# A change to a kernel

A Trainium2 kernel in Tile for eight cores. Each change is traced through the code before it is run; then its result is given, and at the end why.

## The inputs

From the reference program:

~~~python
kernel_name = 'mk_seq_preln_d1_jaxref_r4_4bebd8'
~~~

The reference program's inputs, by name, type and shape, before any split over the cores:

~~~text
L0_attn_x: bfloat16 [4, 2048, 256]
L0_attn_Wq: bfloat16 [256, 128]
L0_attn_bq: bfloat16 [128]
L0_attn_Wk: bfloat16 [256, 128]
L0_attn_bk: bfloat16 [128]
L0_attn_Wv: bfloat16 [256, 128]
L0_attn_bv: bfloat16 [128]
L0_attn_Wa: bfloat16 [256, 1]
L0_attn_ba: bfloat16 [1]
L0_attn_Wb: bfloat16 [256, 1]
L0_attn_bb: bfloat16 [1]
L0_attn_Wg: bfloat16 [256, 128]
L0_attn_bg: bfloat16 [128]
L0_attn_Wo: bfloat16 [128, 256]
L0_attn_bo: bfloat16 [256]
L0_ffn_gamma_x: bfloat16 [256]
L0_ffn_gamma_slot: bfloat16 [256]
L0_ffn_slot_embeds: bfloat16 [8, 128, 256]
L0_ffn_w1: bfloat16 [256, 1024]
L0_ffn_w2: bfloat16 [1024, 256]
~~~

## The kernel

This version passes the check below. Parts that the changes do not touch are left out, as marked.

~~~python
import numpy as np
import ml_dtypes
import concourse.bass as bass
import concourse.tile as tile
from concourse import mybir
from concourse.libnrt import PhysicalAddress, get_dma_mask_from_physical, logical_to_physical_core_id
F32 = mybir.dt.float32
BF = mybir.dt.bfloat16
ACT = mybir.ActivationFunctionType
ALU = mybir.AluOpType
AX = mybir.AxisListType
PIECES = [[0], [1], [2], [3], [4], [5], [6], [7]]
RG = [list(range(8))]
HEAD = 78.0
ZMIN = 1e-33
CORES = ("core_a", "core_b", "hbm")
def input_shard_spec():
    return {
        "L0_attn_x": (("core_a", "core_b"), "hbm", None),
        "L0_ffn_slot_embeds": (CORES, None, None),
    }
def _constants():
    i = np.arange(128)
    ident = (i[:, None] == i[None, :]).astype(np.float32)
    ms = []
    for l in range(6):
        m = 1 << l
        bs, bt = i[:, None] // m, i[None, :] // m
        ms.append(-((bs % 2 == 0) & (bt == bs + 1)).astype(np.float32))
    return np.concatenate([ident] + ms, axis=1).astype(ml_dtypes.bfloat16)
def kernel(tc: tile.TileContext, ins: dict, outs: list) -> None:
    nc = tc.nc
    out = outs[0]
    P = 128
    NT = 8
    x = ins["L0_attn_x"]
    W = {k: ins["L0_attn_W" + k] for k in "qkvabgo"}
# ... lines 38 to 40 left out
    odd = nc.inline_tensor(
        np.tile((np.arange(8) % 2).astype(np.float32)[:, None], (1, 128)), name="oddcore"
    )
    with tc.sbuf_pool(name="sb", bufs=1) as sb:
        ps_cm = tc.psum_pool(name="ps", bufs=1)
        ps, n1, n2 = ps_cm.__enter__(), 4, 2
        def one():
            return ps.tile([P, 512], F32, name="one", tag="one", bufs=n1)
        def oneb():
            return ps.tile([P, 1024], BF, name="oneb", tag="one", bufs=n1)
        def two():
            return ps.tile([P, 1024], F32, name="two", tag="two", bufs=n2)
        def twob():
            return ps.tile([P, 2048], BF, name="twob", tag="two", bufs=n2)
        v4 = lambda p_: p_[:, 0:512].rearrange("p (j t) -> p j t", t=P)
        G = [slice(0, 4), slice(4, 8)]
        xs = sb.tile([P, NT, 256], BF, name="xs")
# ... lines 58 to 61 left out
        consts = sb.tile([P, 7, P], BF, name="consts")
        cr = cst[:, :].rearrange("p (l t) -> p l t", l=7)
        wq = sb.tile([P, 2, P], BF, name="wq")
        wg = sb.tile([P, 2, P], BF, name="wg")
        wkv = sb.tile([P, 2, 256], BF, name="wkv")
        wab = sb.tile([P, 2, 2], BF, name="wab")
        wo = sb.tile([P, 256], BF, name="wo")
        se = sb.tile([P, 256], BF, name="se")
        w1 = sb.tile([P, 2, 1024], BF, name="w1")
        w2 = sb.tile([P, 8, 256], BF, name="w2")
        bkv = sb.tile([1, 256], BF, name="bkv")
        bo = sb.tile([1, 256], BF, name="bo")
        bob = sb.tile([P, 256], BF, name="bob")
        bcb = sb.tile([P, 4], BF, name="bcb")
        gam = sb.tile([P, 2, 2], BF, name="gam")
        hodd = sb.tile([P, 1], F32, name="hodd")
        row = lambda h: h.rearrange("(a n) -> a n", a=1)
        wr = lambda k: W[k].rearrange("(k p) c -> p k c", p=P)
        nc.sync.dma_start(out=consts[:, 0, :], in_=cr[:, 0, :])
        nc.sync.dma_start(out=wab[:, :, 0:1], in_=wr("a"))
        nc.sync.dma_start(out=wkv[:, :, 0:128], in_=wr("k"))
        nc.scalar.dma_start(out=wab[:, :, 1:2], in_=wr("b"))
        nc.sync.dma_start(out=wkv[:, :, 128:256], in_=wr("v"))
        nc.gpsimd.dma_start(out=bcb[:, 2:3], in_=row(b_["a"]).to_broadcast([P, 1]))
        nc.gpsimd.dma_start(out=bkv[0:1, 0:128], in_=row(b_["k"]))
        nc.gpsimd.dma_start(out=bkv[0:1, 128:256], in_=row(b_["v"]))
        nc.gpsimd.dma_start(out=bcb[:, 3:4], in_=row(b_["b"]).to_broadcast([P, 1]))
        nc.gpsimd.dma_start(out=bcb[:, 0:1], in_=b_["q"].rearrange("(p n) -> p n", n=1))
        nc.gpsimd.dma_start(out=bcb[:, 1:2], in_=b_["g"].rearrange("(p n) -> p n", n=1))
        nc.sync.dma_start(out=wq[:], in_=wr("q"))
        nc.sync.dma_start(out=wg[:], in_=wr("g"))
        nc.sync.dma_start(out=se[:], in_=ins["L0_ffn_slot_embeds"].rearrange("a p d -> (a p) d"))
        nc.sync.dma_start(out=consts[:, 1:7, :], in_=cr[:, 1:7, :])
        nc.sync.dma_start(out=gam[:, 0, :], in_=ins["L0_ffn_gamma_x"].rearrange("(k p) -> p k", p=P))
# ... lines 96 to 100 left out
        nc.sync.dma_start(out=w2[:], in_=ins["L0_ffn_w2"].rearrange("(k p) h -> p k h", p=P))
        ident = consts[:, 0, :]
        at_cm = tc.sbuf_pool(name="at", bufs=1)
        at = at_cm.__enter__()
        ones = sb.tile([1, P], BF, name="ones")
        nc.vector.memset(ones[:], 1.0)
        mhalf = sb.tile([P, NT], F32, name="mhalf")
        nc.vector.memset(mhalf[:], -0.5)
        warm = sb.tile([P, 512], BF, name="warm")
        nc.vector.memset(warm[:], 0.0)
        def heat(n):
            pw = one()
            for _ in range(n):
                nc.tensor.matmul(pw[:], warm[:, 0:P], warm[:], start=True, stop=True)
        Xs = [None] + [at.tile([P, NT, P], BF, name=f"X{l}") for l in range(1, 7)]
        for l in range(1, 6):
            nc.vector.memset(Xs[l][:].bitcast(F32), 0.0)
        heat(22)
        pin = tc.keep_in_program_order
        order = tc.manual_schedule(engines={mybir.EngineType.DVE, mybir.EngineType.Activation, mybir.EngineType.Pool})
        order.__enter__()
        def rpow(o, i, c, op):
            nc.gpsimd.tensor_scalar(o, i, c, None, op)
            nc.gpsimd.tensor_tensor(o, o, mhalf[:, 0:o.shape[1]], ALU.pow)
        ia = at.tile([P, NT, P], BF, name="ia")
        nc.scalar.copy(out=ia[:], in_=ident.unsqueeze(1).to_broadcast([P, NT, P]))
        nc.scalar.preload_act_table_set("sigmoid_and_others")
        st = at.tile([P, NT, 6], F32, name="st1")
        mv = at.tile([P, NT, 2], F32, name="mv1")
        rstd = at.tile([P, NT], F32, name="rstd1")
        nmr = at.tile([P, NT], F32, name="nmr1")
        xn = at.tile([P, NT, 256], BF, name="xn")
        xnT = at.tile([P, 2, NT, P], BF, name="xnT")
        bc = sb.tile([P, 4], F32, name="bc")
        for g in range(2):
            sl = G[g]
            for j in range(4 * g, 4 * g + 4):
                nc.vector.bn_stats(out=st[:, j, :], in_=xs[:, j, :])
            for j in range(4 * g, 4 * g + 4):
                nc.vector.bn_aggr(out=mv[:, j, :], in_=st[:, j, :])
            rpow(rstd[:, sl], mv[:, sl, 1], 1e-5, ALU.add)
        ptx = [[None, None], [None, None]]
        def xnt(g, k):
            e = nc.vector.tensor_copy if k == 0 else nc.scalar.copy
            e(out=xnT[:, k, G[g], :], in_=v4(ptx[g][k]))
        for g in range(2):
            sl = G[g]
            nc.vector.scalar_tensor_tensor(nmr[:, sl], mv[:, sl, 0], -1.0, rstd[:, sl], ALU.mult, ALU.mult)
            for j in range(4 * g, 4 * g + 4):
                if j % 4 != 1:
                    if j == 7:
                        xnt(0, 0)
                    nc.vector.tensor_scalar(xn[:, j, :], xs[:, j, :], mv[:, j, 0:1], rstd[:, j:j + 1],
                                            ALU.subtract, ALU.mult)
                else:
                    nc.scalar.activation(xn[:, j, :], xs[:, j, :], ACT.Identity, bias=nmr[:, j:j + 1], scale=rstd[:, j:j + 1])
            for k in range(2):
                ptx[g][k] = oneb()
                for j in range(4 * g, 4 * g + 4):
                    nc.tensor.transpose(ptx[g][k][:, (j % 4) * P:(j % 4 + 1) * P], xn[:, j, k * P:(k + 1) * P], ident)
        xnt(0, 1)
        xnt(1, 0)
        xnt(1, 1)
        nc.vector.tensor_copy(out=bc[:], in_=bcb[:])
        qT = at.tile([P, NT, P], BF, name="qT")
        gT = at.tile([P, NT, P], BF, name="gT")
        arow = at.tile([P, NT, P], F32, name="arow")
        brw = at.tile([P, NT, P], BF, name="brw")
        bcol = at.tile([P, NT], F32, name="bcol")
        a0b = at.tile([1, NT], BF, name="a0b")
        D = at.tile([P, NT, P], BF, name="D")
        Db = at.tile([P, NT, P], BF, name="Db")
        kn = at.tile([P, NT, P], BF, name="kn")
        bv_bk = at.tile([P, NT, 256], BF, name="bvbk")
        kss = at.tile([P, NT], F32, name="kss")
        kri = at.tile([P, NT], F32, name="kri")
        kjunk = at.tile([P, P], BF, name="kjunk")
        qg = at.tile([P, NT, P], BF, name="qg")
        nbg = at.tile([P, NT], F32, name="nbg")
        gC = at.tile([P, NT], F32, name="gC")
        dcol = at.tile([P, NT], F32, name="dcol")
        dk = at.tile([P, NT, P], BF, name="dk")
        gI = at.tile([P, NT, P], BF, name="gI")
        knT = at.tile([P, NT, P], BF, name="knT")
        B = at.tile([P, NT, P], BF, name="B")
        Bl = [at.tile([P, NT, P], BF, name=f"B{l}") for l in range(6)]
        T = at.tile([P, NT, P], BF, name="T")
        R = at.tile([P, NT, P], BF, name="R")
        wm = at.tile([P, 2], F32, name="wm")
        sej = at.tile([P, 256], F32, name="sej")
        xsc = at.tile([P, NT, 256], BF, name="xsc")
        woc = at.tile([P, 256], BF, name="woc")
        seT = sb.tile([P, 2, P], BF, name="seT")
        ssq = at.tile([P, 2], F32, name="ssq")
        sen = at.tile([P, 256], BF, name="sen")
        gcol = at.tile([P, 2], F32, name="gcol")
        gxc = sb.tile([P, 2], F32, name="gxc")
        SL = at.tile([P, 2, 5, P], BF, name="SL")
        MN = at.tile([P, 2, 5, 2, P], BF, name="MN")
        bc4 = lambda c, sl: c[:, sl].unsqueeze(2).to_broadcast([P, 4, P])
        fl = lambda t: t.rearrange("p j t -> p (j t)")
        mk = lambda l: consts[:, 1 + l, :].unsqueeze(1).to_broadcast([P, 4, P])
        def proj(g, kind):
            pp = one()
            for k in range(2):
                if kind in "ab":
                    lhs = wab[:, k, "ab".index(kind):"ab".index(kind) + 1].to_broadcast([P, P])
                else:
                    lhs = (wq if kind == "q" else wg)[:, k, :]
                nc.tensor.matmul(pp[:], lhs, xnT[:, k, G[g], :], start=(k == 0), stop=(k == 1))
            return pp
        def alpha(g):
            sl = G[g]
            pa = proj(g, "a")
            nc.scalar.activation(arow[:, sl, :], v4(pa), ACT.Sigmoid, bias=bc[:, 2:3])
            nc.vector.tensor_copy(out=a0b[0:1, sl], in_=arow[0:1, sl, 0])
            nc.vector.memset(arow[:, sl, 0:1], 0.0)
            nc.vector.tensor_tensor_scan(fl(D[:, sl, :]), fl(arow[:, sl, :]), fl(ia[:, sl, :]), 0.0, ALU.mult, ALU.add)
        pkv = []
        def kv(g):
            pk = two()
            for j in range(4 * g, 4 * g + 4):
                o = pk[:, (j % 4) * 256:(j % 4 + 1) * 256]
                nc.tensor.matmul(o, ones[:], bkv[:], start=True, stop=False)
                for k in range(2):
                    nc.tensor.matmul(o, xnT[:, k, j, :], wkv[:, k, :], start=False, stop=(k == 1))
            pkv.append(pk[:].rearrange("p (j t) -> p j t", t=256))
        def norms(g):
            for j in range(4 * g, 4 * g + 4):
                nc.scalar.activation(kjunk[:], pkv[g][:, j % 4, 0:P], ACT.Square, accum_out=kss[:, j:j + 1])
            rpow(kri[:, G[g]], kss[:, G[g]], 1e-24, ALU.max)
        def keys(g):
            nc.vector.tensor_mul(kn[:, G[g], :], pkv[g][:, :, 0:P], bc4(kri, G[g]))
            pt = oneb()
            for j in range(4 * g, 4 * g + 4):
                nc.tensor.transpose(pt[:, (j % 4) * P:(j % 4 + 1) * P], kn[:, j, :], ident)
            return pt
        def keys_t(g, pt):
            nc.vector.tensor_copy(out=knT[:, G[g], :], in_=v4(pt))
            pb2 = one()
            for j in range(4 * g, 4 * g + 4):
                nc.tensor.matmul(pb2[:, (j % 4) * P:(j % 4 + 1) * P], knT[:, j, :], knT[:, j, :], start=True, stop=True)
            return pb2
        def beta(g):
            pb = proj(g, "b")
            nc.scalar.activation(brw[:, G[g], :], v4(pb), ACT.Sigmoid, bias=bc[:, 3:4])
        def gram(g, pb2):
            sl = G[g]
            nc.vector.tensor_mul(B[:, sl, :], v4(pb2), Db[:, sl, :])
            nc.vector.tensor_mul(Bl[0][:, sl, :], B[:, sl, :], mk(0))
            pt = one()
            nc.tensor.matmul(pt[:], ident, ia[:, sl, :], start=True, stop=False)
            for j in range(4 * g, 4 * g + 4):
                nc.tensor.matmul(pt[:, (j % 4) * P:(j % 4 + 1) * P], Bl[0][:, j, :], ident, start=False, stop=(j % 4 == 3))
            nc.vector.tensor_mul(Bl[1][:, sl, :], B[:, sl, :], mk(1))
            nc.vector.tensor_add(R[:, sl, :], ia[:, sl, :], Bl[0][:, sl, :])
            nc.gpsimd.tensor_mul(Bl[3][:, sl, :], B[:, sl, :], mk(3))
            return pt
        alpha(0)
        kv(0)
        alpha(1)
        kv(1)
        norms(0)
        norms(1)
        beta(0)
        beta(1)
        nc.vector.tensor_copy(out=dcol[:], in_=D[:, :, P - 1])
        t0 = keys(0)
        nc.vector.tensor_mul(Db[:, G[0], :], D[:, G[0], :], brw[:, G[0], :])
        p0 = keys_t(0, t0)
        t1 = keys(1)
        nc.vector.tensor_mul(Db[:, G[1], :], D[:, G[1], :], brw[:, G[1], :])
        pz = one()
        for j in range(NT):
            for k in range(2):
                nc.tensor.matmul(pz[:, j:j + 1], xnT[:, k, j, :], wab[:, k, 1:2], start=(k == 0), stop=(k == 1))
        nc.scalar.activation(bcol[:], pz[:, 0:NT], ACT.Sigmoid, bias=bc[:, 3:4])
        for j in range(NT):
            nc.scalar.activation(bv_bk[:, j, 0:P], pkv[j // 4][:, j % 4, P:256], ACT.Copy, scale=bcol[:, j:j + 1])
        nc.scalar.activation(sej[:], se[:], ACT.Square, accum_out=ssq[:, 0:1])
        pt0 = gram(0, p0)
        nc.scalar.copy(out=T[:, G[0], :], in_=v4(pt0))
        p1 = keys_t(1, t1)
        pt1 = gram(1, p1)
        for l in range(4, 6):
            for g in range(2):
                nc.gpsimd.tensor_mul(Bl[l][:, G[g], :], B[:, G[g], :], mk(l))
        rpow(ssq[:, 1:2], ssq[:, 0:1], 1e-24, ALU.max)
        for g in range(2):
            nc.gpsimd.tensor_mul(dk[:, G[g], :], kn[:, G[g], :], bc4(dcol, G[g]))
        for g in range(2):
            nc.vector.tensor_mul(Bl[2][:, G[g], :], B[:, G[g], :], mk(2))
        pg, pgv = [], []
        def gamma():
            pc = one()
            for j in range(NT):
                nc.tensor.matmul(pc[:, j:j + 1], D[0:1, j, :], a0b[0:1, j:j + 1], start=True, stop=True)
            nc.vector.scalar_tensor_tensor(nbg[:], pc[:, 0:NT], -1.0, bcol[:], ALU.mult, ALU.mult)
            pg.append(two())
            for j in range(NT):
                nc.tensor.matmul(pg[0][:, j * P:(j + 1) * P], a0b[0:1, j:j + 1].to_broadcast([1, P]), D[0:1, j, :], start=True, stop=True)
            pgv.append(pg[0][:].rearrange("p (j t) -> p j t", t=P))
            nc.vector.tensor_copy(out=gC[:], in_=pgv[0][:, :, P - 1])
        def bk(js):
            for j in js:
                nc.vector.tensor_scalar(bv_bk[:, j, P:256], kn[:, j, :], nbg[:, j:j + 1], None, ALU.mult)
        pqg = {}
        def qgate(kind, g):
            w, dst, f, c_ = (wq, qT, ACT.Identity, 0) if kind == "q" else (wg, gT, ACT.Sigmoid, 1)
            if g == 0:
                pqg[kind] = two()
                for h in range(2):
                    for k in range(2):
                        nc.tensor.matmul(pqg[kind][:, 512 * h:512 * h + 512], w[:, k, :], xnT[:, k, G[h], :], start=(k == 0), stop=(k == 1))
            nc.scalar.activation(dst[:, G[g], :], v4(pqg[kind][:, 512 * g:512 * g + 512]), f, bias=bc[:, c_:c_ + 1])
            if kind == "q":
                nc.vector.tensor_mul(qg[:, G[g], :], qT[:, G[g], :], pgv[0][:, G[g], :])
        def slot_embeds():
            nc.vector.tensor_scalar(sen[:], se[:], ssq[:, 1:2], None, ALU.mult)
            nc.vector.tensor_copy(out=gxc[:], in_=gam[:, 0, :])
            nc.vector.scalar_tensor_tensor(gcol[:], gam[:, 0, :], 16.0, gam[:, 1, :], ALU.mult, ALU.mult)
            pt = oneb()
            for k in range(2):
                nc.tensor.transpose(pt[:, k * P:(k + 1) * P], sen[:, k * P:(k + 1) * P], ident)
            for k in range(2):
                nc.vector.tensor_scalar(seT[:, k, :], pt[:, k * P:(k + 1) * P], gcol[:, k:k + 1], None, ALU.mult)
        def centre(which):
            src, dst = (wo, woc) if which == 0 else (bob, bob)
            nc.scalar.activation(sej[:], src[:], ACT.Copy, scale=-1.0 / 256, accum_out=wm[:, which:which + 1])
            nc.gpsimd.tensor_scalar(dst[:], src[:], wm[:, which:which + 1], None, ALU.add)
        def state_init():
            for g in range(2):
                nc.gpsimd.tensor_mul(gI[:, G[g], :], ia[:, G[g], :], bc4(gC, G[g]))
            nc.gpsimd.memset(SL[:, :, 0, :], 0.0)
            for h in range(2):
                nc.gpsimd.tensor_copy(out=MN[:, h, 0, :, :], in_=ia[:, 0:2, :])
            nc.gpsimd.dma_start(out=hodd[:], in_=odd[bass.ds(pid, 1), :].rearrange("a p -> p a"))
        side = {
            1: [gamma, lambda: bk(range(0, 4))],
            2: [state_init, lambda: bk(range(4, 8)), lambda: qgate("q", 0)],
            3: [lambda: qgate("q", 1), slot_embeds],
            4: [lambda: qgate("g", 0), lambda: centre(0)],
            5: [lambda: qgate("g", 1), lambda: centre(1)],
        }
        for l in range(1, 7):
            m = 1 << l
            X = Xs[l]
            def cols(t, j0, j1, par):
                v = t[:, j0:j1, :].rearrange("p j (n two m) -> p (j n) two m", two=2, m=m)
                return v[:, :, par, :]
            def pv(p_):
                return p_[:, 0:256].rearrange("p (n m) -> p n m", m=m)
            def pj(p_, j):
                n = 64 // m
                return pv(p_)[:, (j % 4) * n:(j % 4 + 1) * n, :]
            if l < 6:
                for g in range(2):
                    if l == 1 and g == 1:
                        nc.scalar.copy(out=T[:, G[1], :], in_=v4(pt1))
                    px = one()
                    for j in range(4 * g, 4 * g + 4):
                        nc.tensor.matmul(pj(px, j), Bl[l][:, j, :], cols(T, j, j + 1, 0), start=True, stop=True)
                    nc.scalar.copy(out=cols(X, 4 * g, 4 * g + 4, 0), in_=pv(px))
                for g in range(2):
                    js = range(4 * g, 4 * g + 4)
                    pr = one()
                    for j in js:
                        nc.tensor.matmul(pj(pr, j), X[:, j, :], cols(R, j, j + 1, 1), start=True, stop=True)
                    ptt = one()
                    nc.tensor.matmul(pv(ptt), ident, cols(T, 4 * g, 4 * g + 4, 0), start=True, stop=False)
                    for j in js:
                        nc.tensor.matmul(pj(ptt, j), R[:, j, :], cols(X, j, j + 1, 0), start=False, stop=(j % 4 == 3))
                    nc.scalar.copy(out=cols(T, 4 * g, 4 * g + 4, 0), in_=pv(ptt))
                    nc.vector.tensor_add(cols(R, 4 * g, 4 * g + 4, 1), cols(R, 4 * g, 4 * g + 4, 1), pv(pr))
                for f in side[l]:
                    f()
            else:
                H = slice(64, 128)
                for g in range(2):
                    px = one()
                    for j in range(4 * g, 4 * g + 4):
                        nc.tensor.matmul(px[H, (j % 4) * 64:(j % 4 + 1) * 64], B[0:64, j, H], T[0:64, j, 0:64], start=True, stop=True)
                    nc.scalar.activation(X[H, G[g], 0:64], px[H, 0:256].rearrange("p (j t) -> p j t", t=64), ACT.Copy, scale=-1.0)
                for g in range(2):
                    pr = one()
                    for j in range(4 * g, 4 * g + 4):
                        nc.tensor.matmul(pr[0:64, (j % 4) * 64:(j % 4 + 1) * 64], X[H, j, 0:64], R[H, j, H], start=True, stop=True)
                    nc.vector.tensor_copy(out=R[0:64, G[g], H], in_=pr[0:64, 0:256].rearrange("p (j t) -> p j t", t=64))
        order.__exit__(None, None, None)
        seTall = sb.tile([P, 8, 2, P], BF, name="seTall")
        with tc.collective(replica_groups=RG, shared_outs=[seTall[:]], sems=1) as cc:
            (r,) = cc.sems
            inc = cc.remote_dma_broadcast_einops(seTall[:], seT[:], remote_sem=r, repeat="R p k f -> S p R k f")
            cc.wait_inc(r, inc, acquire=[seTall[:]])
        uw = at.tile([P, NT, 256], BF, name="uw")
        nwT = at.tile([P, NT, P], BF, name="nwT")
        Pm = at.tile([P, NT, P], BF, name="Pm")
        for h in (0, 2, 1, 3):
            pu = one()
            for jj in range(2):
                j = 2 * h + jj
                nc.tensor.matmul(pu[:, jj * 256:(jj + 1) * 256], R[:, j, :], bv_bk[:, j, :], start=True, stop=True)
            e = nc.scalar.copy if h in (0, 1) else nc.vector.tensor_copy
            e(out=uw[:, 2 * h:2 * h + 2, :], in_=pu[:].rearrange("p (j t) -> p j t", t=256))
        for h in (0, 2, 1, 3):
            pp = one()
            s2 = slice(2 * h, 2 * h + 2)
            nc.tensor.matmul(pp[:, 0:256], ident, gI[:, s2, :], start=True, stop=False)
            for jj in range(2):
                j = 2 * h + jj
                nc.tensor.matmul(pp[:, jj * P:(jj + 1) * P], uw[:, j, P:256], dk[:, j, :], start=False, stop=(jj == 1))
            e = nc.vector.tensor_copy if h in (0, 1) else nc.scalar.copy
            e(out=Pm[:, s2, :], in_=pp[:, 0:256].rearrange("p (j t) -> p j t", t=P))
        Ssend = at.tile([P, P], BF, name="Ssend")
        for c in range(4):
            for h in range(2):
                j = 4 * h + c
                pz = one()
                if c < 3:
                    nc.tensor.matmul(pz[:, P:256], Pm[:, j, :], MN[:, h, c, 0, :], start=True, stop=True)
                nc.tensor.matmul(pz[:, 256:384], MN[:, h, c, 0, :], Pm[:, j, :], start=True, stop=True)
                if c < 3:
                    nc.scalar.copy(out=MN[:, h, c + 1, :, :], in_=pz[:, P:384].rearrange("p (a t) -> p a t", t=P))
                else:
                    nc.scalar.copy(out=MN[:, h, 4, 1, :], in_=pz[:, 256:384])
                ps_ = one()
                nc.tensor.matmul(ps_[:, 0:P], dk[:, j, :], uw[:, j, 0:P], start=True, stop=(c == 0))
                if c > 0:
                    nc.tensor.matmul(ps_[:, 0:P], Pm[:, j, :], SL[:, h, c, :], start=False, stop=not (c == 3 and h == 1))
                if c == 3 and h == 1:
                    nc.tensor.matmul(ps_[:, 0:P], MN[:, 1, 4, 1, :], SL[:, 0, 4, :], start=False, stop=True)
                    nc.vector.tensor_copy(out=Ssend[:], in_=ps_[:, 0:P])
                else:
                    nc.vector.tensor_copy(out=SL[:, h, c + 1, :], in_=ps_[:, 0:P])
        Sall = at.tile([P, 8, P], BF, name="Sall")
        sin = at.tile([P, P], BF, name="sin")
        S4 = at.tile([P, P], BF, name="S4")
        with tc.collective(replica_groups=RG, shared_outs=[Sall[:]], sems=1) as cc:
            (r,) = cc.sems
            inc = cc.remote_dma_broadcast_einops(Sall[:], Ssend[:], remote_sem=r, repeat="R p f -> S p R f")
            cc.wait_inc(r, inc, acquire=[Sall[:]])
        pw = two()
        for g in range(2):
            for j in range(4 * g, 4 * g + 4):
                nc.tensor.matmul(pw[:, j * P:(j + 1) * P], bv_bk[:, j, P:256], R[:, j, :], start=True, stop=True)
            e = nc.vector.tensor_copy if g == 0 else nc.scalar.copy
            e(out=nwT[:, G[g], :], in_=v4(pw[:, 512 * g:512 * g + 512]))
        V1 = at.tile([P, NT, P], BF, name="V1")
        S0 = at.tile([P, NT, P], BF, name="S0")
        UT = at.tile([P, NT, P], BF, name="UT")
        PT = at.tile([P, NT, P], BF, name="PT")
        oT = sb.tile([P, NT, P], BF, name="oT")
        pv1 = two()
        for g in range(2):
            for c in range(4):
                j = 4 * g + c
                nc.tensor.matmul(pv1[:, j * P:(j + 1) * P], MN[:, g, c, 0, :], nwT[:, j, :], start=True, stop=True)
            e = nc.vector.tensor_copy if g == 0 else nc.scalar.copy
            e(out=V1[:, G[g], :], in_=v4(pv1[:, 512 * g:512 * g + 512]))
        pus, pss = two(), two()
        for g in range(2):
            for c in range(4):
                j = 4 * g + c
                nc.tensor.matmul(pus[:, j * P:(j + 1) * P], bv_bk[:, j, 0:P], R[:, j, :], start=(c == 0), stop=False)
                nc.tensor.matmul(pus[:, j * P:(j + 1) * P], SL[:, g, c, :], nwT[:, j, :], start=False, stop=False)
                nc.tensor.matmul(pss[:, j * P:(j + 1) * P], SL[:, g, c, :], ident, start=(c == 0), stop=False)
        p4s = one()
        nc.tensor.matmul(p4s[:, 0:P], ident, SL[:, 0, 4, :], start=True, stop=False)
        def centred(g):
            for j in range(4 * g, 4 * g + 4):
                pin(nc.vector.scalar_tensor_tensor(xsc[:, j, :], xs[:, j, :], mv[:, j, 0:1], bob[:], ALU.subtract, ALU.add))
        centred(0)
        def xt_start(o, g, k):
            for j in range(4 * g, 4 * g + 4):
                nc.tensor.matmul(o[:, (j % 4) * P:(j % 4 + 1) * P], xsc[:, j, k * P:(k + 1) * P], ident, start=(j % 4 == 0), stop=False)
        px = [[one()[:] for k in range(2)], None]
        for k in range(2):
            xt_start(px[0][k], 0, k)
        even = (pid // 2) * 2
        nc.vector.tensor_scalar(sin[:], Sall[:, bass.ds(even, 1), :].rearrange("p a f -> p (a f)"), hodd[:], None, ALU.mult)
        nc.tensor.matmul(p4s[:, 0:P], MN[:, 0, 4, 1, :], sin[:], start=False, stop=True)
        nc.vector.tensor_copy(out=S4[:], in_=p4s[:, 0:P])
        centred(1)
        st2 = sb.tile([P, NT, 6], F32, name="st2")
        mv2 = sb.tile([P, NT, 2], F32, name="mv2")
        r2 = sb.tile([P, NT], F32, name="r2")
        x1 = sb.tile([P, NT, 256], F32, name="x1")
        xc = sb.tile([P, NT, 256], BF, name="xc")
        xcT = sb.tile([P, 2, NT, P], BF, name="xcT")
        for g in range(2):
            sl = G[g]
            s_ = sin if g == 0 else S4
            hf = slice(512 * g, 512 * g + 512)
            nc.tensor.matmul(pus[:, hf], s_[:], V1[:, sl, :], start=False, stop=True)
            nc.scalar.copy(out=UT[:, sl, :], in_=v4(pus[:, hf]))
        junk = sb.tile([P, 1], F32, name="junk")
        for g in range(2):
            sl = G[g]
            s_ = sin if g == 0 else S4
            hf = slice(512 * g, 512 * g + 512)
            nc.tensor.matmul(pss[:, hf], s_[:], MN[:, g, 0:4, 1, :], start=False, stop=True)
            nc.scalar.copy(out=S0[:, sl, :], in_=v4(pss[:, hf]))
        nc.scalar.activation(junk[:], S4[:, 0:1], ACT.Exp, scale=0.0)
        q = lambda p_, j: p_[:, (j % 4) * P:(j % 4 + 1) * P]
        for g in range(2):
            p4 = one()
            for j in range(4 * g, 4 * g + 4):
                nc.tensor.matmul(q(p4, j), UT[:, j, :], qT[:, j, :], start=True, stop=True)
            nc.vector.tensor_mul(PT[:, G[g], :], v4(p4), D[:, G[g], :])
        for g in range(2):
            p5 = one()
            for j in range(4 * g, 4 * g + 4):
                nc.tensor.matmul(q(p5, j), kn[:, j, :], PT[:, j, :], start=True, stop=False)
                nc.tensor.matmul(q(p5, j), S0[:, j, :], qg[:, j, :], start=False, stop=True)
            nc.vector.tensor_mul(oT[:, G[g], :], v4(p5), gT[:, G[g], :])
        def xc_start(g):
            t = two()
            for h in range(2):
                nc.tensor.matmul(t[:, 512 * h:512 * h + 512], ident, xsc[:, 4 * g + 2 * h:4 * g + 2 * h + 2, :], start=True, stop=False)
            return t
        t = two()
        px[1] = [t[:, 0:512], t[:, 512:1024]]
        for k in range(2):
            xt_start(px[1][k], 1, k)
        py = [xc_start(0), None]
        for g in range(2):
            for k in range(2):
                nc.tensor.matmul(px[g][k], woc[:, k * P:(k + 1) * P], oT[:, G[g], :], start=False, stop=True)
            for k in range(2):
                e = nc.vector.tensor_copy if k == 0 else nc.scalar.copy
                e(out=xcT[:, k, G[g], :], in_=v4(px[g][k]))
            if g == 1:
                py[1] = xc_start(1)
            for jj in range(4):
                nc.tensor.matmul(py[g][:, jj * 256:(jj + 1) * 256], oT[:, 4 * g + jj, :], woc[:], start=False, stop=(jj % 2 == 1))
            nc.scalar.copy(out=xc[:, G[g], :], in_=py[g][:].rearrange("p (j t) -> p j t", t=256))
        ps_cm.__exit__(None, None, None)
        ps_cm = tc.psum_pool(name="psb", bufs=1, reuse_waits="tile")
        ps, n1, n2 = ps_cm.__enter__(), 2, 3
        def ln2(g):
            sl = G[g]
            for j in range(4 * g, 4 * g + 4):
                nc.vector.bn_stats(out=st2[:, j, :], in_=xc[:, j, :])
            for j in range(4 * g, 4 * g + 4):
                nc.vector.bn_aggr(out=mv2[:, j, :], in_=st2[:, j, :])
            rpow(r2[:, sl], mv2[:, sl, 1], 3.90625e-32, ALU.max)
# ... lines 547 to 549 left out
        E1 = ff.tile([P, NT, 1024], BF, name="E1")
        nm = ff.tile([P, NT], F32, name="nm")
        nm1 = ff.tile([P, NT], F32, name="nm1")
        z1 = ff.tile([P, NT], F32, name="z1")
        xw = ff.tile([P, NT, 257], BF, name="xw")
        wt = ff.tile([P, NT], F32, name="wt")
        wr2 = ff.tile([P, NT], F32, name="wr2")
        cn4 = ff.tile([P, 1], F32, name="cn4")
        cb = ff.tile([P, 1], BF, name="cb")
        cr1 = ff.tile([1, 1], BF, name="cr1")
        cneg = ff.tile([P, 1], F32, name="cneg")
        ET = ff.tile([P, 8, 1024], BF, name="ET")
        with tc.manual_schedule(engines={mybir.EngineType.DVE, mybir.EngineType.Activation}):
# ... lines 563 to 576 left out
        pt = oneb()
# ... lines 578 to 589 left out
        def transpose_e1(j0):
            pt = twob()
            for jj in range(2):
                for e in range(8):
                    o = 1024 * jj + e * P
                    nc.tensor.transpose(pt[:, o:o + P], E1[:, j0 + jj, e * P:(e + 1) * P], ident)
            return pt
        def store_et(pt, j0, copy):
            for jj in range(2):
                j = j0 + jj
                copy(out=ET[:, :, j * P:(j + 1) * P], in_=pt[:, 1024 * jj:1024 * jj + 1024].rearrange("p (e t) -> p e t", t=P))
        for j0 in (0, 2):
            store_et(transpose_e1(j0), j0, nc.scalar.copy)
        stg = ff.tile([P, 8, 260], BF, name="stg")
        rcv = ff.tile([P, 8, 260], BF, name="rcv")
        prc = ff.tile([P, 8, 256], BF, name="prc")
        zs = ff.tile([P, 8], F32, name="zs")
        rz = ff.tile([P, 8], F32, name="rz")
        bad = ff.tile([P, 1], F32, name="bad")
        bad8 = ff.tile([P, 8], F32, name="bad8")
# ... lines 610 to 625 left out
        evs = [ff.tile([P, 8, 256], BF, name=f"ev{j}") for j in range(NT)]
        flag = ff.tile([1, 1], mybir.dt.int32, name="flag")
        onec = ff.tile([P, 1], BF, name="onec")
        nc.vector.memset(onec[:], 1.0)
        fsum = ff.tile([P, 1], BF, name="fsum")
        def tail(first):
            hT = ff.tile([P, 8, 512], BF, name="hT", tag="hT")
            stp = ff.tile([P, 4, 256], BF, name="stp", tag="stp")
            with tc.collective(replica_groups=RG, shared_outs=[rcv[:], prc[:]] + [e[:] for e in evs], sems=2 * NT + 4) as cc:
                body(first, hT, stp, cc)
        def body(first, hT, stp, cc):
# ... lines 637 to 651 left out
            with tc.manual_schedule(engines={mybir.EngineType.DVE, mybir.EngineType.Activation}):
                lsv = rcv[:].rearrange("p (b h) f -> p b h f", h=2)
                wgt = ff.tile([P, 4, 2], F32, name="wgt", tag="wgt")
                zz = ff.tile([P, 4, 2], F32, name="zz", tag="zz")
                dc = ff.tile([P, 4], F32, name="dc", tag="dc")
# ... lines 657 to 666 left out
                dg = ff.tile([P, 4, 2, P], BF, name="dg", tag="dg")
                slT = ff.tile([P, 2, 4, P], BF, name="slT", tag="slT")
# ... lines 669 to 752 left out
        def exact_dispatch():
            xh = ff.tile([P, NT, 256], BF, name="xh")
# ... lines 755 to 762 left out
            for e in range(8):
# ... lines 764 to 768 left out
                nms = ff.tile([P, 1], F32, name="nms", tag="nms", bufs=2)
# ... lines 770 to 772 left out
                E2T = ff.tile([P, 1024], BF, name="E2T", tag="E2T", bufs=2)
# ... lines 774 to 777 left out
                E2 = ff.tile([P, NT, P], BF, name="E2", tag="E2", bufs=2)
# ... lines 779 to 793 left out
~~~

## The check

Each version is built for the chip and then run in the instruction-level simulator with its race detector on. The run must end, and the outputs must be finite and agree with the reference within bounds. A version can fail by a data race, a semaphore race, a deadlock, NaN or inf, wrong values, a read of memory that it has not written, or a refusal by the build. The simulator fills memory that was never written with NaN and refuses most reads of bytes that still belong to an earlier tile. Tile gives a tile its slot at its first write; tiles of one tag take their slots in the order in which the code first writes them, while other ready work may be reordered; a deadlock over slots is found when the kernel is built. The race detector takes semaphore waits and drains, with what follows from them, as order. Queue order serves between TensorE's matmuls and transposes, except in the row-tile case below; on another engine it does not order a compute instruction's write after an earlier compute instruction's read, whatever the distance. It also counts as data races, when nothing orders them, two engines on one PSUM bank and 32-partition quadrant, reads included; two matmuls from different row tiles of one tiling mode into one bank and quadrant; and two Pool instructions in which different Q7 cores both read or both write the same 16 partitions, the cores being counted from each operand's start partition. A wait on an engine's compute instruction covers its earlier compute instructions. Most reads of SBUF or PSUM bytes last written under another tensor's name are refused, padding included.

## Change 1, to the kernel above

~~~diff
--- before.py
+++ after.py
@@ -115,10 +115,11 @@
         Xs = [None] + [at.tile([P, NT, P], BF, name=f"X{l}") for l in range(1, 7)]
         for l in range(1, 6):
             nc.vector.memset(Xs[l][:].bitcast(F32), 0.0)
-        heat(22)
         pin = tc.keep_in_program_order
-        order = tc.manual_schedule(engines={mybir.EngineType.DVE, mybir.EngineType.Activation, mybir.EngineType.Pool})
+        order = tc.manual_schedule(
+            engines={mybir.EngineType.PE, mybir.EngineType.DVE, mybir.EngineType.Activation, mybir.EngineType.Pool})
         order.__enter__()
+        heat(17)
         def rpow(o, i, c, op):
             nc.gpsimd.tensor_scalar(o, i, c, None, op)
             nc.gpsimd.tensor_tensor(o, o, mhalf[:, 0:o.shape[1]], ALU.pow)
@@ -158,6 +159,7 @@
                 ptx[g][k] = oneb()
                 for j in range(4 * g, 4 * g + 4):
                     nc.tensor.transpose(ptx[g][k][:, (j % 4) * P:(j % 4 + 1) * P], xn[:, j, k * P:(k + 1) * P], ident)
+            heat(3 - g)
         xnt(0, 1)
         xnt(1, 0)
         xnt(1, 1)
@@ -217,14 +219,15 @@
             nc.vector.memset(arow[:, sl, 0:1], 0.0)
             nc.vector.tensor_tensor_scan(fl(D[:, sl, :]), fl(arow[:, sl, :]), fl(ia[:, sl, :]), 0.0, ALU.mult, ALU.add)
         pkv = []
-        def kv(g):
-            pk = two()
-            for j in range(4 * g, 4 * g + 4):
-                o = pk[:, (j % 4) * 256:(j % 4 + 1) * 256]
-                nc.tensor.matmul(o, ones[:], bkv[:], start=True, stop=False)
+        def kv(g, c):
+            if c == 0:
+                pkv.append(two()[:].rearrange("p (j t) -> p j t", t=256))
+            cs = slice(c * P, (c + 1) * P)
+            for j in range(4 * g, 4 * g + 4):
+                o = pkv[g][:, j % 4, cs]
+                nc.tensor.matmul(o, ones[:], bkv[:, cs], start=True, stop=False)
                 for k in range(2):
-                    nc.tensor.matmul(o, xnT[:, k, j, :], wkv[:, k, :], start=False, stop=(k == 1))
-            pkv.append(pk[:].rearrange("p (j t) -> p j t", t=256))
+                    nc.tensor.matmul(o, xnT[:, k, j, :], wkv[:, k, cs], start=False, stop=(k == 1))
         def norms(g):
             for j in range(4 * g, 4 * g + 4):
                 nc.scalar.activation(kjunk[:], pkv[g][:, j % 4, 0:P], ACT.Square, accum_out=kss[:, j:j + 1])
@@ -245,46 +248,54 @@
             pb = proj(g, "b")
             nc.scalar.activation(brw[:, G[g], :], v4(pb), ACT.Sigmoid, bias=bc[:, 3:4])
         def gram(g, pb2):
+            nc.vector.tensor_mul(B[:, G[g], :], v4(pb2), Db[:, G[g], :])
+            nc.vector.tensor_mul(Bl[0][:, G[g], :], B[:, G[g], :], mk(0))
+        def level0(g):
+            pt = one()
+            nc.tensor.matmul(pt[:], ident, ia[:, G[g], :], start=True, stop=False)
+            for j in range(4 * g, 4 * g + 4):
+                nc.tensor.matmul(pt[:, (j % 4) * P:(j % 4 + 1) * P], Bl[0][:, j, :], ident, start=False, stop=(j % 4 == 3))
+            nc.scalar.copy(out=T[:, G[g], :], in_=v4(pt))
+        def level0_r(g):
             sl = G[g]
-            nc.vector.tensor_mul(B[:, sl, :], v4(pb2), Db[:, sl, :])
-            nc.vector.tensor_mul(Bl[0][:, sl, :], B[:, sl, :], mk(0))
-            pt = one()
-            nc.tensor.matmul(pt[:], ident, ia[:, sl, :], start=True, stop=False)
-            for j in range(4 * g, 4 * g + 4):
-                nc.tensor.matmul(pt[:, (j % 4) * P:(j % 4 + 1) * P], Bl[0][:, j, :], ident, start=False, stop=(j % 4 == 3))
             nc.vector.tensor_mul(Bl[1][:, sl, :], B[:, sl, :], mk(1))
             nc.vector.tensor_add(R[:, sl, :], ia[:, sl, :], Bl[0][:, sl, :])
-            nc.gpsimd.tensor_mul(Bl[3][:, sl, :], B[:, sl, :], mk(3))
-            return pt
+        def beta_v(js):
+            for j in js:
+                nc.scalar.activation(bv_bk[:, j, 0:P], pkv[j // 4][:, j % 4, P:256], ACT.Copy, scale=bcol[:, j:j + 1])
         alpha(0)
-        kv(0)
         alpha(1)
-        kv(1)
+        kv(0, 0)
+        kv(1, 0)
         norms(0)
         norms(1)
         beta(0)
         beta(1)
+        kv(0, 1)
+        kv(1, 1)
+        pz = one()
+        for j in range(NT):
+            for k in range(2):
+                nc.tensor.matmul(pz[:, j:j + 1], xnT[:, k, j, :], wab[:, k, 1:2], start=(k == 0), stop=(k == 1))
         nc.vector.tensor_copy(out=dcol[:], in_=D[:, :, P - 1])
         t0 = keys(0)
         nc.vector.tensor_mul(Db[:, G[0], :], D[:, G[0], :], brw[:, G[0], :])
         p0 = keys_t(0, t0)
         t1 = keys(1)
         nc.vector.tensor_mul(Db[:, G[1], :], D[:, G[1], :], brw[:, G[1], :])
-        pz = one()
-        for j in range(NT):
-            for k in range(2):
-                nc.tensor.matmul(pz[:, j:j + 1], xnT[:, k, j, :], wab[:, k, 1:2], start=(k == 0), stop=(k == 1))
         nc.scalar.activation(bcol[:], pz[:, 0:NT], ACT.Sigmoid, bias=bc[:, 3:4])
-        for j in range(NT):
-            nc.scalar.activation(bv_bk[:, j, 0:P], pkv[j // 4][:, j % 4, P:256], ACT.Copy, scale=bcol[:, j:j + 1])
-        nc.scalar.activation(sej[:], se[:], ACT.Square, accum_out=ssq[:, 0:1])
-        pt0 = gram(0, p0)
-        nc.scalar.copy(out=T[:, G[0], :], in_=v4(pt0))
+        beta_v(range(0, 6))
+        gram(0, p0)
         p1 = keys_t(1, t1)
-        pt1 = gram(1, p1)
-        for l in range(4, 6):
+        level0(0)
+        level0_r(0)
+        gram(1, p1)
+        beta_v(range(6, 8))
+        level0_r(1)
+        for l in range(3, 6):
             for g in range(2):
                 nc.gpsimd.tensor_mul(Bl[l][:, G[g], :], B[:, G[g], :], mk(l))
+        nc.scalar.activation(sej[:], se[:], ACT.Square, accum_out=ssq[:, 0:1])
         rpow(ssq[:, 1:2], ssq[:, 0:1], 1e-24, ALU.max)
         for g in range(2):
             nc.gpsimd.tensor_mul(dk[:, G[g], :], kn[:, G[g], :], bc4(dcol, G[g]))
@@ -305,16 +316,19 @@
             for j in js:
                 nc.vector.tensor_scalar(bv_bk[:, j, P:256], kn[:, j, :], nbg[:, j:j + 1], None, ALU.mult)
         pqg = {}
-        def qgate(kind, g):
-            w, dst, f, c_ = (wq, qT, ACT.Identity, 0) if kind == "q" else (wg, gT, ACT.Sigmoid, 1)
+        def qg_mm(kind, g):
             if g == 0:
                 pqg[kind] = two()
-                for h in range(2):
-                    for k in range(2):
-                        nc.tensor.matmul(pqg[kind][:, 512 * h:512 * h + 512], w[:, k, :], xnT[:, k, G[h], :], start=(k == 0), stop=(k == 1))
-            nc.scalar.activation(dst[:, G[g], :], v4(pqg[kind][:, 512 * g:512 * g + 512]), f, bias=bc[:, c_:c_ + 1])
-            if kind == "q":
-                nc.vector.tensor_mul(qg[:, G[g], :], qT[:, G[g], :], pgv[0][:, G[g], :])
+            for k in range(2):
+                nc.tensor.matmul(pqg[kind][:, 512 * g:512 * g + 512], (wq if kind == "q" else wg)[:, k, :], xnT[:, k, G[g], :],
+                                 start=(k == 0), stop=(k == 1))
+        def q_out(h):
+            nc.scalar.activation(qT[:, 2 * h:2 * h + 2, :], pqg["q"][:, 256 * h:256 * h + 256].rearrange("p (j t) -> p j t", t=P),
+                                 ACT.Identity, bias=bc[:, 0:1])
+        def g_out(g):
+            nc.scalar.activation(gT[:, G[g], :], v4(pqg["g"][:, 512 * g:512 * g + 512]), ACT.Sigmoid, bias=bc[:, 1:2])
+        def q_gamma(g):
+            nc.vector.tensor_mul(qg[:, G[g], :], qT[:, G[g], :], pgv[0][:, G[g], :])
         def slot_embeds():
             nc.vector.tensor_scalar(sen[:], se[:], ssq[:, 1:2], None, ALU.mult)
             nc.vector.tensor_copy(out=gxc[:], in_=gam[:, 0, :])
@@ -336,11 +350,12 @@
                 nc.gpsimd.tensor_copy(out=MN[:, h, 0, :, :], in_=ia[:, 0:2, :])
             nc.gpsimd.dma_start(out=hodd[:], in_=odd[bass.ds(pid, 1), :].rearrange("a p -> p a"))
         side = {
-            1: [gamma, lambda: bk(range(0, 4))],
-            2: [state_init, lambda: bk(range(4, 8)), lambda: qgate("q", 0)],
-            3: [lambda: qgate("q", 1), slot_embeds],
-            4: [lambda: qgate("g", 0), lambda: centre(0)],
-            5: [lambda: qgate("g", 1), lambda: centre(1)],
+            1: ([lambda: qg_mm("q", 0)], [lambda: qg_mm("q", 1), gamma, lambda: bk(range(0, 4))]),
+            2: ([lambda: q_out(0)], [state_init, lambda: bk(range(4, 8))]),
+            3: ([lambda: q_out(1)], [slot_embeds]),
+            4: ([lambda: q_out(2), lambda: qg_mm("g", 0)], [lambda: q_gamma(0)]),
+            5: ([lambda: q_out(3), lambda: qg_mm("g", 1)], [lambda: q_gamma(1)]),
+            6: ([], [lambda: g_out(0), lambda: g_out(1), lambda: centre(0), lambda: centre(1)]),
         }
         for l in range(1, 7):
             m = 1 << l
@@ -356,11 +371,13 @@
             if l < 6:
                 for g in range(2):
                     if l == 1 and g == 1:
-                        nc.scalar.copy(out=T[:, G[1], :], in_=v4(pt1))
+                        level0(1)
                     px = one()
                     for j in range(4 * g, 4 * g + 4):
                         nc.tensor.matmul(pj(px, j), Bl[l][:, j, :], cols(T, j, j + 1, 0), start=True, stop=True)
                     nc.scalar.copy(out=cols(X, 4 * g, 4 * g + 4, 0), in_=pv(px))
+                for f in side[l][0]:
+                    f()
                 for g in range(2):
                     js = range(4 * g, 4 * g + 4)
                     pr = one()
@@ -372,7 +389,7 @@
                         nc.tensor.matmul(pj(ptt, j), R[:, j, :], cols(X, j, j + 1, 0), start=False, stop=(j % 4 == 3))
                     nc.scalar.copy(out=cols(T, 4 * g, 4 * g + 4, 0), in_=pv(ptt))
                     nc.vector.tensor_add(cols(R, 4 * g, 4 * g + 4, 1), cols(R, 4 * g, 4 * g + 4, 1), pv(pr))
-                for f in side[l]:
+                for f in side[l][1]:
                     f()
             else:
                 H = slice(64, 128)
@@ -386,6 +403,8 @@
                     for j in range(4 * g, 4 * g + 4):
                         nc.tensor.matmul(pr[0:64, (j % 4) * 64:(j % 4 + 1) * 64], X[H, j, 0:64], R[H, j, H], start=True, stop=True)
                     nc.vector.tensor_copy(out=R[0:64, G[g], H], in_=pr[0:64, 0:256].rearrange("p (j t) -> p j t", t=64))
+                for f in side[l][1]:
+                    f()
         order.__exit__(None, None, None)
         seTall = sb.tile([P, 8, 2, P], BF, name="seTall")
         with tc.collective(replica_groups=RG, shared_outs=[seTall[:]], sems=1) as cc:
~~~

### Trace

1. Hunks in order.
 - `heat(22)` becomes `heat(17)` inside the manual schedule, which now also lists `EngineType.PE`. Tag "one".
 - `heat(3 - g)` after each group's transposes: one more "one" tile per g.
 - `kv(g, c)`: K and V columns are written separately into one "two" tile per g, which is 2 banks.
 - `gram` is split into `gram`, `level0` and `level0_r`; `beta_v` is new. Tag "one"; T, R, Bl.
 - The prologue is reordered; `pz` comes earlier; Bl[3] moves into the Pool loop.
 - `qgate` is split into `qg_mm`, `q_out` (four quarters), `g_out` and `q_gamma`. Tag "two".
 - `side` becomes pairs: part [0] runs before the pr/ptt loop, part [1] after it. Level 6 gets a list too.

2. PSUM budget. `n1, n2 = 4, 2`: "one" is [P,512] F32 = 2 KiB = 1 bank, times 4; "two" is 2 banks, times 2. That makes 8 banks, unchanged. With PE listed in `manual_schedule`, PE joins DVE, Activation and Pool in issuing as the code is written. A PE instruction that waits for a slot therefore holds every later matmul.

3. "one" in the opening. First writes: heat#1, ptx00, ptx01, heat#2 fill four slots. ptx10 can take heat#1's slot, as heat has no reader. Does ptx11 wait in a circle? It needs ptx00 (or heat#2) released. ptx00's reader is `xnt(0, 0)` on DVE at j == 7, ahead of xn[7], and it needs only the g=0 transposes. The third heat can use heat#2 or ptx01, and `xnt(0, 1)` on ACT follows xn[1] and xn[5]. No cycle arises here.

4. `kv` accumulation. For g=0, j=0, c=0 the output is columns 0:128 of bank 0, with start=True, then two adding matmuls; j=1 writes 256:384 in the same bank, again with start. The first group is complete by then, so clearing its bits loses nothing. For c=1, j=0 writes 128:256 with start: the Trainium skill's PSUM page says `first_mm` clears bits over the bank, not data, so the finished K columns survive for `keys`. `bkv[:, cs]` and `wkv[:, k, cs]` are [1,128] and [128,128] and match. ACT's `norms` reading the bank against kv(0,1) writing it is a same-tile bank dependency that Tile serializes. On PE, kv(0,1) follows the beta projections; norms needs only kv(·,0). This closes.

5. "one" in the middle. `pz`, t0, p0 and t1 can be live together: four. pz leaves at `bcol`, whose ACT predecessors (norms, beta) need only earlier matmuls. t0 leaves at knT's copy. p0 leaves at `gram(0, p0)`, which precedes `keys_t(1, t1)` in code. `level0(0)` has p1 plus freed slots. Bl[0] for G[1] is written by `gram(1, p1)` before `level0(1)` reads it; R for G[1] by `level0_r(1)` before level 1 uses it. Bl[3] is filled on Pool before level 3. No unwritten read shows.

6. "two", counted by first write. #1 pkv[0] and #2 pkv[1] come from kv(0,0) and kv(1,0). #3 is `pqg["q"]` at level 1, in `side[1][0]`. #1's last readers are keys(0) on DVE and `beta_v(range(0, 6))` on ACT, both written before the level loop. #4 is `pg[0]` in gamma, `side[1][1]`; #2's last reader is `beta_v(range(6, 8))`, also before the loop. Both slots turn over without trouble.

7. #5 is `pqg["g"]`, first written by `lambda: qg_mm("g", 0)` in `side[4][0]`. Is either slot free by then?
 - `pqg["q"]` is read by `q_out(0)` at level 2, `q_out(1)` at 3, `q_out(2)` at 4 just before this point (columns 512:768), and `q_out(3)` at level 5 in `side[5][0]` (columns 768:1024). It is still live.
 - `pg[0]` is read by gC's copy in gamma, by `q_gamma(0)` in `side[4][1]`, and by `q_gamma(1)` in `side[5][1]` through `pgv[0][:, G[1], :]`. It is still live too.
 So #5 needs either `q_out(3)` or `q_gamma(1)` to finish.

8. Can those run while PE stands at level 4's `qg_mm("g", 0)`? `q_out(3)` is on ACT, an ordered engine. Before it in ACT's program stand level 4's `nc.scalar.copy(out=cols(T, ...), in_=pv(ptt))` for g=0 and g=1, and level 5's X copies. Level 4's ptt is written by PE matmuls placed after `for f in side[l][0]`, hence behind `qg_mm("g", 0)`. ACT therefore cannot reach `q_out(3)`.
 `q_gamma(1)` is on DVE, behind level 4's `tensor_add` of `pv(pr)`, another matmul behind the same point; it also reads qT's last quarter from `q_out(3)`. That exit is shut as well.

9. Could PE go past? Before the change PE was not listed and could reorder, and `qgate("q", 1)` stood at level 3, so the q tile was done by level 4. Now PE is listed and the last q reader has moved to level 5. A larger n2 is not in force either: `n1, n2 = ..., 2, 3` comes only with the later "psb" pool. The circle is: PE `qg_mm("g",0)` → slot release → ACT `q_out(3)` → ACT T copy at level 4 → PE ptt at level 4 → PE `qg_mm("g",0)`. Even with PE left free to reorder, tile #5 would simply be written later; the listing of PE is what closes the ring.

10. Remaining places. `g_out` and `centre` at level 6 write gT, woc and bob before their later uses; `sej` is shared between the ssq Square and `centre` under tracked dependencies. `q_gamma(0)` at level 4 follows `q_out(0)` and `q_out(1)`. Quarter slices 256*h of 1024 stay in bounds. The hidden lines of body and exact_dispatch come after and do not bear on this.

11. Weighing: the slot ring in steps 7 to 9 does not depend on data or timing, and is met while the schedule is being built, before any value is computed. No other fault was found. The forecast is a deadlock over the "two" slots, reported by the build.

Verdict before the run: it deadlocks (chance of passing: 4 in 100).

### Result

The version deadlocked.

~~~text
concourse.bass_interp.DeadlockException: Deadlock detected!
Tile two_649 (needed by I-650, InstMatmult from kernel.py::323) is waiting for a slot of tag 'two' (without tag= or offset=, a tile's tag is its name) of pool 'ps' (bufs=2); all of that tag's slots are held by two_485, two_526.
If the tiles on a line above must be live at the same time, raise bufs= for their tag or give some of them another tag.
Core 0, ins I-651, InstMatmult from kernel.py::323 deadlocked waiting for instruction I-650, InstMatmult from kernel.py::323 to start in instruction I-651
Core 0, ins I-653, InstMatmult from kernel.py::385 deadlocked waiting for instruction I-651, InstMatmult from kernel.py::323 to start in instruction I-653
Core 0, ins I-654, InstMatmult from kernel.py::385 deadlocked waiting for instruction I-653, InstMatmult from kernel.py::385 to start in instruction I-654
Core 0, ins I-655, InstMatmult from kernel.py::385 deadlocked waiting for instruction I-654, InstMatmult from kernel.py::385 to start in instruction I-655
Core 0, ins I-658, InstMatmult from kernel.py::387 deadlocked waiting for instruction I-653, InstMatmult from kernel.py::385 to start in instruction I-658
Core 0, ins I-658, InstMatmult from kernel.py::387 deadlocked waiting for instruction I-656, InstMatmult from kernels/tile_own_6
~~~

## Trying a fix

Steps 7 to 9 found it: `two_649` is `pqg["g"]`, first written by I-650 (line 323); `two_485` and `two_526` are `pqg["q"]` and `pg[0]`. I-653 to I-655 (385) fill level 4's `pr`; I-658 (387) starts `ptt`. The last line is cut. Tile #5 must follow `q_out(3)`.

~~~diff
--- before.py
+++ after.py
@@ -354,6 +354,6 @@
             2: ([lambda: q_out(0)], [state_init, lambda: bk(range(4, 8))]),
             3: ([lambda: q_out(1)], [slot_embeds]),
-            4: ([lambda: q_out(2), lambda: qg_mm("g", 0)], [lambda: q_gamma(0)]),
-            5: ([lambda: q_out(3), lambda: qg_mm("g", 1)], [lambda: q_gamma(1)]),
+            4: ([lambda: q_out(2)], [lambda: q_gamma(0)]),
+            5: ([lambda: q_out(3), lambda: qg_mm("g", 0), lambda: qg_mm("g", 1)], [lambda: q_gamma(1)]),
             6: ([], [lambda: g_out(0), lambda: g_out(1), lambda: centre(0), lambda: centre(1)]),
         }
~~~

At level 5, `q_out(3)` needs only work written before `qg_mm("g", 0)`, so one "two" slot frees while `pg[0]` keeps the other. Counted in code order, "one" never needs more than four live tiles and "two" never more than two, and both g halves still precede `g_out`. A race or a slot fault in left-out lines, hidden by the early stop, is the remaining risk; the budget is unchanged, so a pass is likely. Chance of passing: 88 in 100.

The patched version passed the check.

The run confirms that writing `pqg["g"]` after `q_out(3)` ends the deadlock, and that the check finds nothing further; the patched version was not run on a chip. The patch cures the fault. It gives up the first g half as level 4's filler, and at level 5 both halves wait behind a slot that `q_out(3)` frees. Putting `q_out(3)` ahead of `qg_mm("g", 0)` within level 4 would be another place to mend; that order was not run.

## Why change 1 failed

A tile waits for a slot of its tag, as the message says, and by the code's engine list nothing on an ordered engine passes that wait, so the last reader of some slot must be able to run without any instruction that stands behind the tile's first write. Before the change the q and gamma tiles both had their last readers in `qgate("q", 1)` at level 3, ahead of `qgate("g", 0)` at level 4, and PE was not listed. The change lists PE and moves both last readers to level 5, where they depend on matmuls behind the g tile's first write.

On a chip. The build stops while the instructions are being ordered, so no program exists and nothing reaches a chip.

The trace in hindsight. The deciding steps were 7 and 8, which hold. The message bears out step 9's ring up to the level-4 matmuls; the ACT and DVE links are not in its printed part, and rest on the code.

Step 5 counts one tile too many: `p0`'s first matmul reads `knT`, whose copy is t0's last reader, so of pz, t0, p0 and t1 at most three are live together; its conclusion stands. The pass of the patched version shows that the earlier "one" and "two" turnovers close as steps 3, 5 and 6 conclude.

To carry over. When an engine is added to a manual schedule and readers of a PSUM tile are moved later, list each tag's live tiles at every first write, and check that some slot's last reader does not sit behind that write in the ordered engines, directly or through what it waits for.
